# A change to a kernel

A Trainium2 kernel in raw Bass. Each change is traced through the code before it is run; then its result is given, and at the end why.

## The inputs

From the reference program:

~~~python
kernel_name = 'mk_adaln_ffn_d4_seqx_r8_2e5187'
~~~

The reference program's inputs, by name, type and shape:

~~~text
x: float32 [64, 32, 512]
cond_128: float32 [64, 128]
fside_S_0: float32 [32]
L0_cond_weight: float32 [32, 8, 9]
L0_cond_c_weight: float32 [32, 128]
L0_ffn_base_W: float32 [512, 512]
L0_ffn_gate_W: float32 [28, 512]
L0_ffn_lora_A: float32 [28, 8, 512]
L0_ffn_lora_B: float32 [28, 512, 8]
L1_cond_W0: float32 [128, 128]
L1_cond_b0: float32 [128]
L1_cond_W1: float32 [128, 128]
L1_cond_b1: float32 [128]
L1_cond_W2: float32 [128, 8]
L1_cond_b2: float32 [8]
L1_cond_weight: float32 [8, 32, 32, 1]
L1_cond_bias_k: float32 [8, 32]
L1_ffn_w: float32 [512, 512]
L1_ffn_b: float32 [512]
L2_cond_W0: float32 [128, 128]
L2_cond_b0: float32 [128]
L2_cond_W1: float32 [128, 128]
L2_cond_b1: float32 [128]
L2_cond_W2: float32 [128, 8]
L2_cond_b2: float32 [8]
L2_cond_weight: float32 [8, 32, 32, 1]
L2_cond_bias_k: float32 [8, 32]
L2_ffn_W_gate: float16 [1792, 512]
L2_ffn_W_up: float16 [1792, 512]
L2_ffn_W_down: float16 [512, 1792]
L3_cond_W0: float32 [128, 128]
L3_cond_b0: float32 [128]
L3_cond_W1: float32 [128, 128]
L3_cond_b1: float32 [128]
L3_cond_W2: float32 [128, 8]
L3_cond_b2: float32 [8]
L3_cond_weight: float32 [8, 32, 32, 1]
L3_cond_bias_k: float32 [8, 32]
L3_ffn_gate_w: float32 [513, 3]
L3_ffn_gate_b: float32 [3]
L3_ffn_w1: float32 [3, 512, 512]
L3_ffn_b1: float32 [3, 512]
L3_ffn_w2: float32 [3, 512, 512]
L3_ffn_b2: float32 [3, 512]
~~~

## The kernel

This version passes the check below. Parts that the changes do not touch are left out, as marked.

~~~python
from contextlib import ExitStack
import concourse.bass as bass
from concourse import mybir
F32 = mybir.dt.float32
F32R = mybir.dt.float32r
I32 = mybir.dt.int32
BF16 = mybir.dt.bfloat16
U32 = mybir.dt.uint32
ALU = mybir.AluOpType
ACT = mybir.ActivationFunctionType
AX = mybir.AxisListType
P = 128
BATCH, CH, D = 64, 32, 512
BPT = P // CH
TILES = BATCH // BPT
# ... lines 16 to 18 left out
KT = D // P
TAPS, CONV_GROUPS = 9, 4
PH = 4
# ... lines 22 to 24 left out
ER = E0 * RANK
HB = ER // 2
LORA_SCALE = 2.0
MIX = 8
MIXC = 132
HID = 128
COND_LAYERS = 3
AGW = CH * CH
AGB = AGW + CH
# ... lines 34 to 39 left out
FT = D // P
VIS = int(CH * 0.3)
LAG2, HSLOTS = 2, 3
SLOTS, SINGLE, EARLY = BATCH // BPT, 14, 10
# ... lines 44 to 50 left out
class Chain:
    def __init__(self, eng, sem):
        self.eng, self.sem, self.base, self.k = eng, sem, 0, 0
    def begin(self, base):
        self.base, self.k = base, 0
    def link(self, ins):
        self.k += 1
        ins.then_inc(self.sem, 1)
        self.eng.wait_ge(self.sem, self.base + self.k)
# ... lines 60 to 64 left out
def build(nc, x_rows, x_taps, cond_t, fside, cw_t, conv_w, l0_w, l0_ga, l0_lb,
          mlp_w01, mlp_w2, mlp_b01, mlp_b2, mix_w, l1_w, l1_b,
          wg, wu, wd, gate_w, gate_w_last, gate_b, w1, b1, w2, b2, out):
    with ExitStack() as ctx:
        def sb(name, shape, dt, stack=ctx):
            return stack.enter_context(nc.sbuf_tensor(name, shape, dt))
        def sem(name):
            return ctx.enter_context(nc.semaphore(name))
# ... lines 73 to 76 left out
        aggd = nc.dram_tensor("aggd", [COND_LAYERS * BATCH, AGB], F32, kind="Internal").ap()
# ... lines 78 to 95 left out
        ones = sb("ones", [P, P], F32)
# ... lines 97 to 101 left out
        with ExitStack() as st:
            conv_raw = sb("conv_raw", [P, SHIFTS, P], F32, st)
            ga_raw = sb("ga_raw", [P, KT, ER + E0], F32, st)
            w0_raw = sb("w0_raw", [P, KT, D], F32, st)
            lb_raw = sb("lb_raw", [HB, 2, D], F32, st)
            w1_raw = sb("w1_raw", [P, KT, D], F32, st)
            wq_rows = sb("wq_rows", [P, KT, D], BF16, st)
            condt = sb("condt", [P, BATCH], F32, st)
            cw4 = sb("cw4", [P, P], F32, st)
            fs4 = sb("fs4", [P, 1], F32, st)
            mw01 = sb("mw01", [P, COND_LAYERS, 2, HID], F32, st)
# ... lines 113 to 129 stand in the diff
        wur = sb("wur", [P, MT * D], F32R)
        with ExitStack() as st:
            wda = sb("wda", [P, W1_AT + 8 * D * 2], F32R, st)
        with ExitStack() as st:
# ... lines 134 to 137 left out
        with ExitStack() as st:
# ... lines 139 to 163 left out
            gah = sb("gah", [P, KT, ER + E0], F32R, st)
            gal = sb("gal", [P, KT, ER + E0], F32R, st)
            w0h = sb("w0h", [P, KT, D], F32R, st)
            w0l = sb("w0l", [P, KT, D], F32R, st)
            lbh = sb("lbh", [HB, 2, D], F32R, st)
# ... lines 169 to 206 left out
        low = sb("low", [BATCH, BATCH], F32)
# ... lines 208 to 211 left out
        rt = sb("rt", [P, 200], F32)
# ... lines 213 to 221 left out
        bank = [ctx.enter_context(nc.psum_tensor(f"bank{i}", [P, 512], F32)) for i in range(8)]
        p_cv, p_tt, p_gh, p_c1, p_qt, p_y1 = bank[0], bank[1], bank[2], bank[4], bank[5], bank[6]
        p_ga, p_ht = p_gh[:, 0:ER + E0], p_gh[0:HB, 256:512]
        p_y0 = (bank[3], bank[7])
# ... lines 226 to 232 stand in the diff
        s_m1, s_g1, s_at, s_att, s_atc, s_agc = (
            sem(f"s_{n}") for n in "m1 g1 at att atc agc".split())
        s_sw, s_wqf, s_wqr, s_wqt, s_wqc = (sem(f"s_{n}") for n in "sw wqf wqr wqt wqc".split())
        ch_set = sem("ch_set")
        d_tap, d_xin, d_st1 = ([sem(f"d_{n}{i}") for i in range(2)] for n in "tap xin st1_".split())
        (s_taph, s_tapl, s_cv, s_cvs, s_tt, s_t0h, s_t0l, s_ga, s_gd, s_ge, s_hm, s_ht, s_hth, s_htl, s_base, s_y0,
         s_x1, s_x1h, s_x1l, s_x1b, s_bdf, s_bdh, s_bdl, s_cd1, s_c1, s_qb, s_qt, s_qtc, s_y1, s_yt, s_x2) = (
            sem(f"s1_{n}") for n in ("taph tapl cv cvs tt t0h t0l ga gd ge hm ht hth htl base y0 "
                                     "x1 x1h x1l x1b bdf bdh bdl cd1 c1 qb qt qtc y1 yt x2").split())
        ch_gate, ch_q = sem("ch_gate"), sem("ch_q")
        d_xc = [sem(f"d_xc{i}") for i in range(2)]
        d_bias, d_xres, d_st = sem("d_bias"), sem("d_xres"), sem("d_st")
        s_xch, s_xclp, s_xcld, s_gf, s_gh, s_gl, s_cond, s_tf, s_th, s_tld, s_tlp, s_res, s_tr2, s_te2 = (
            sem(f"s2_{n}") for n in "xch xclp xcld gf gh gl cond tf th tld tlp res tr2 te2".split())
        d_w2, d_raw = sem("d_w2"), sem("d_raw")
        d_late = [sem(f"d_late{i}") for i in range(2)]
        s_w3, s_w4 = sem("s_w3"), sem("s_w4")
        s_gate, s_up, s_sil, s_hf, s_hh, s_hl, s_down = (sem(f"s2_{n}") for n in "gate up sil hf hh hl down".split())
        d_b1, d_b2, d_tsd, d_gsd = (sem(f"d3_{n}") for n in "b1 b2 tsd gsd".split())
        d_gb, d_out = ([sem(f"d3_{n}{i}") for i in range(2)] for n in "gb out".split())
        d_gt, d_gg = [sem(f"d3_gt{i}") for i in range(3)], [sem(f"d3_gg{i}") for i in range(4)]
        (s_k, s_x3h, s_x3l, s_c3, s_te, s_lg, s_rsum, s_dd, s_ee, s_miss, s_gates, s_cls, s_clsd, s_ranks,
         s_hot, s_perm, s_idx) = (sem(f"r_{n}") for n in ("k x3h x3l c3 te lg rsum dd ee miss gates cls clsd ranks "
                                                         "hot perm idx").split())
        (s_xt, s_xth, s_xtl, s_pre, s_s1, s_f1, s_f2, s_hw, s_tr, s_hth3, s_htl3, s_dn, s_out) = (
            sem(f"s3_{n}") for n in "xt xth xtl pre s1 f1 f2 hw tr hth htl dn out".split())
        d_end, s_prod = sem("d3_end"), sem("s3_prod")
        ch_rt, ch_b, ch_xb = sem("ch_rt"), sem("ch_b"), sem("ch_xb")
        block = ctx.enter_context(nc.Block())
        @block.sync
        def _(sp):
# ... lines 264 to 273 left out
                sp.dma_start(xd[t], xo[:, t % 2]).then_inc(d_st1[t % 2], 16)
            load_tap(0)
            sp.dma_start(condt[:], cond_t).then_inc(d_cond, 16)
# ... lines 277 to 286 stand in the diff
            sp.dma_start(b1b[:], l1_b.partition_broadcast(P)).then_inc(d_b1b, 16)
            load_tap(2)
            sp.dma_start(gwb[:], gate_w_last.partition_broadcast(P)).then_inc(d_l3, 16)
            sp.dma_start(gbb[:], gate_b.partition_broadcast(P)).then_inc(d_l3, 16)
            def store_agg(l):
                sp.wait_ge(s_agc, 3 * (l + 1))
                sp.dma_start(aggd[l * BATCH:(l + 1) * BATCH, :], aggs[:, l]).then_inc(d_agg, 16)
            def tables(l):
                sp.wait_ge(d_agg, 16 * (l + 1))
                mixed = aggd[l * BATCH:(l + 1) * BATCH, :].rearrange("(t b) n -> b t n", b=BPT)
                for b in range(BPT):
                    rows = slice(CH * b, CH * (b + 1))
                    dst = ag1[rows] if l == 0 else ag23[rows, (l - 1) * TILES:l * TILES]
                    sp.dma_start(dst, mixed[b, :, 0:AGW].rearrange("t (i o) -> i t o", i=CH)).then_inc(d_tab, 16)
                for b in range(BPT):
                    rows = slice(CH * b, CH * (b + 1))
                    sp.dma_start(bcol23[rows, (l - 1) * TILES:l * TILES] if l else bcol1[rows],
                                 mixed[b, :, AGW:AGB].rearrange("t o -> o t"),
# ... lines 305 to 316 left out
            def load_bias():
                sp.dma_start(bias23[:].rearrange("p (b o) -> p b o", o=CH),
                             aggd[BATCH:GT * BPT + BATCH, AGW:AGB].partition_broadcast(P)).then_inc(d_bias, 16)
# ... lines 320 to 389 left out
            rows = [sp.value_load(idx[CH * q:CH * q + 1, SLOTS - 1:SLOTS], min_val=0, max_val=(BATCH - 1) * CH) for q in (0, 1)]
# ... lines 391 to 393 left out
            for q, at in zip((0, 1), rows):
                sp.dma_start(out.rearrange("t p d -> (t p) d")[bass.ds(at, CH), :],
                             ob[CH * q:CH * (q + 1), (SLOTS - 1) % 2]).then_inc(d_end, 16)
            sp.wait_ge(d_end, 16 * BPT)
        @block.gpsimd
        def _(pool):
            nc.gpsimd.memset(ident[:], 0.0).then_inc(s_const, 1)
            nc.gpsimd.memset(mask4[:], 1.0).then_inc(s_const, 1)
            nc.gpsimd.memset(first[:], 0.0).then_inc(s_const, 1)
            nc.gpsimd.memset(ones[:], 1.0).then_inc(s_const, 1)
            nc.gpsimd.iota(iota[:], [[1, E0]], base=0, channel_multiplier=0,
                           allow_small_or_imprecise_dtypes=True).then_inc(s_const, 1)
            pool.wait_ge(s_const, 5)
            nc.gpsimd.affine_select(out=ident[:], in_=ident[:], compare_op=ALU.not_equal, fill=1.0, base=0,
                                    pattern=[[-1, P]], channel_multiplier=1).then_inc(s_const, 1)
            nc.gpsimd.affine_select(out=mask4[:], in_=mask4[:], compare_op=ALU.is_ge, fill=0.0, base=0,
                                    pattern=[[-CH, BPT]], channel_multiplier=1).then_inc(s_const, 1)
            nc.gpsimd.affine_select(out=first[:].rearrange("p (b c) -> p b c", c=CH),
                                    in_=first[:].rearrange("p (b c) -> p b c", c=CH), compare_op=ALU.not_equal,
                                    fill=1.0, base=0, pattern=[[-CH, BPT], [0, CH]], channel_multiplier=1).then_inc(s_const, 1)
# ... lines 414 to 420 stand in the diff
                        dst[:, n].rearrange("p (b o) -> p b o", b=BPT),
                        table[:, n:n + 1, :].to_broadcast([P, BPT, CH]),
                        mask4[:].unsqueeze(2).to_broadcast([P, BPT, CH]), ALU.mult)
                return ins
            def tap_lo(t):
                pool.wait_ge(s_taph, t + 1)
                nc.gpsimd.tensor_tensor(tapl[:], tap[:, t % 2], taph[:].bitcast(F32), ALU.subtract).then_inc(s_tapl, 1)
            def x1_lo(t):
                pool.wait_ge(s_x1h, t + 1)
                nc.gpsimd.tensor_tensor(x1l[:], x1[:], x1h[:].bitcast(F32), ALU.subtract).then_inc(s_x1l, 1)
            def diag_lo(t):
                pool.wait_ge(s_bdh, t + 1)
                nc.gpsimd.tensor_tensor(bd1l[:, t % 2], bd1f[:, t % 2], bd1h[:, t % 2].bitcast(F32),
                                        ALU.subtract).then_inc(s_bdl, 1)
# ... lines 435 to 456 left out
            def diag_rest(n):
                pool.wait_ge(s_gh, n + 1)
                nc.gpsimd.tensor_tensor(bdl[:], bdf[:], bdh[:].bitcast(F32), ALU.subtract).then_inc(s_gl, 1)
            def x_lo(c, j):
                pool.wait_ge(s_xch, c * GT + j + 1)
                nc.gpsimd.tensor_tensor(xcl[:, j % 2], xc[:, j % 2], xch[:, j % 2].bitcast(F32), ALU.subtract).then_inc(s_xclp, 1)
            def t_lo():
                for kt in (0, 2):
                    pool.wait_ge(s_th, kt + 1)
                    nc.gpsimd.tensor_tensor(tl[:, kt], tf[:, kt], th[:, kt].bitcast(F32), ALU.subtract).then_inc(s_tlp, 1)
            W2_COLS = KT * M2 // W2_CHUNKS
            def load_w2(q, matrices):
                cols = slice(q * W2_COLS, (q + 1) * W2_COLS)
                for dst, src in matrices:
                    pool.dma_start(dst[:, cols], src[:, cols]).then_inc(d_w2, 16)
            def step(t):
                x1_lo(t - 1)
                diag_lo(t - 1)
                if t + 2 < TILES:
                    tap_lo(t + 2)
# ... lines 477 to 486 left out
                if t == 2:
                    pool.wait_ge(d_agg, 16 * COND_LAYERS)
                    pool.wait_ge(s_wqt, 4)
                    pool.wait_ge(s_w0l, KT)
                    pool.wait_ge(s_gas, 2)
                    pool.wait_ge(s_lbs, 2)
                    pool.wait_ge(s_atc, 1)
# ... lines 494 to 511 stand in the diff
                nc.gpsimd.tensor_scalar(w1_raw[:, k], w1_raw[:, k], wsc[:, 2, k:k + 1], MAGIC, ALU.mult, ALU.add).then_inc(s_wqf, 1)
            x1_lo(0)
            diag_tile(0)
            diag_lo(0)
            tap_lo(3)
# ... lines 517 to 526 left out
            def split3(e):
                at = W1_AT + e * 8 * D
                for half in range(2):
                    done = 8 * e + 4 * half
                    if done:
                        pool.wait_ge(s_w3, done)
# ... lines 533 to 537 left out
                    for k in range(2):
                        hi = slice(at + (2 * half + k) * D, at + (2 * half + k + 1) * D)
                        lo = slice(hi.start + KT * D, hi.stop + KT * D)
                        pool.wait_ge(s_w3, done + k + 1)
                        nc.gpsimd.tensor_tensor(wda[:, lo], raw3[:, k], wda[:, hi].bitcast(F32), ALU.subtract).then_inc(s_w3, 1)
            LATE_W = ([("w2", n) for n in range(6)] + [x for k in range(KT) for x in (("w2", 6 + k), ("w1", k))]
                      + [("w2", 10), ("w2", 11)])
            def late_load(n):
                kind, k = LATE_W[n]
                src = w2[:, k // FT, k % FT] if kind == "w2" else w1[:, 2, k]
                pool.dma_start(raw3[:, n % 2], src).then_inc(d_late[n % 2], 16)
            def late_split(n):
# ... lines 550 to 559 left out
                nc.gpsimd.tensor_tensor(lo, raw3[:, n % 2], hi.bitcast(F32), ALU.subtract).then_inc(s_w4, 1)
# ... lines 561 to 563 left out
            def constants():
# ... lines 565 to 578 left out
                def blocks(m, op, base, step, channel):
                    view = m[:].rearrange("p (b c) -> p b c", c=CH)
                    return nc.gpsimd.affine_select(out=view, in_=view, compare_op=op, fill=0.0, base=base,
                                                   pattern=[[step, BPT], [0, CH]], channel_multiplier=channel).then_inc(s_k, 1)
                blocks(mvis, ALU.is_ge, 0, -CH, 1)
                blocks(mtxt, ALU.is_ge, -VIS, -CH, 1)
                nc.gpsimd.affine_select(out=selw[:, 60:64], in_=selw[:, 60:64], compare_op=ALU.not_equal, fill=1.0, base=0,
                                        pattern=[[-CH, BPT]], channel_multiplier=1).then_inc(s_k, 1)
                nc.gpsimd.affine_select(out=low[:], in_=low[:], compare_op=ALU.is_ge, fill=0.0, base=-1,
                                        pattern=[[1, BATCH]], channel_multiplier=-1).then_inc(s_k, 1)
# ... lines 589 to 591 left out
            def x3_lo(c, j):
                pool.wait_ge(s_x3h, c * GT + j + 1)
                nc.gpsimd.tensor_tensor(xcl[:, j % 2], xres[:, j], xch[:, j % 2].bitcast(F32), ALU.subtract).then_inc(s_x3l, 1)
# ... lines 595 to 688 left out
        def _(act):
# ... lines 690 to 694 left out
            def tap_hi(t):
                act.wait_ge(d_tap[t % 2], 16 * (t // 2 + 1))
                if t >= 1:
                    act.wait_ge(s_cv, t)
                nc.scalar.activation(taph[:], tap[:, t % 2], ACT.Copy).then_inc(s_taph, 1)
            def conv_out(t):
                act.wait_ge(s_cv, t + 1)
                if t >= 1:
                    act.wait_ge(s_tt, t)
                for b in range(BPT):
                    ins = nc.scalar.activation(cvf[:, b], p_cv[:, b * P:(b + 1) * P], ACT.Identity,
                                               bias=biasb[:, t * BPT + b:t * BPT + b + 1])
                ins.then_inc(s_cvs, 1)
            def t0_hi(t):
                act.wait_ge(s_tt, t + 1)
                if t >= 1:
                    act.wait_ge(s_base, t)
                nc.scalar.activation(t0h[:].rearrange("p a n -> p (a n)"), p_tt[:], ACT.Copy).then_inc(s_t0h, 1)
# ... lines 713 to 735 stand in the diff
            def mixed(l):
                act.wait_ge(s_att, l + 2)
                for src, c0, c1_ in ((bank[5], 0, 3), (bank[6], 3, 6), (bank[4], 6, 8)):
                    nc.scalar.activation(aggs[:, l, c0 * MIXC:c1_ * MIXC], src[0:BATCH, 0:(c1_ - c0) * MIXC], ACT.Copy).then_inc(s_agc, 1)
            def x1_hi(t):
# ... lines 741 to 743 left out
                nc.scalar.activation(x1h[:], x1[:], ACT.Copy).then_inc(s_x1h, 1)
            def diag_hi1(t):
# ... lines 746 to 748 left out
                nc.scalar.activation(bd1h[:, t % 2], bd1f[:, t % 2], ACT.Copy).then_inc(s_bdh, 1)
            def gate_exp(t):
                act.wait_ge(s_gd, t + 1)
                nc.scalar.activation(gs[:, 4:5], gs[:, 3:4], ACT.Exp).then_inc(s_ge, 1)
            def integers_t(t):
# ... lines 754 to 756 left out
                nc.scalar.activation(qt[:].rearrange("p a n -> p (a n)"), p_qt[:].bitcast(BF16)[:, 0:D],
                                     ACT.Copy).then_inc(s_qtc, 1)
            def hidden_hi(t):
# ... lines 760 to 762 left out
                nc.scalar.activation(hts[:, 0].rearrange("p b n -> p (b n)"), p_ht, ACT.Copy).then_inc(s_hth, 1)
# ... lines 764 to 770 left out
            def x_hi(c, j, k, wait_cond=True):
# ... lines 772 to 774 left out
                nc.scalar.activation(xch[:, j % 2], xc[:, j % 2], ACT.Copy).then_inc(s_xch, 1)
            def diag_hi(n):
                act.wait_ge(s_gf, n + 1)
                nc.scalar.activation(bdh[:], bdf[:], ACT.Copy).then_inc(s_gh, 1)
            def t_hi():
                for kt in range(KT):
                    act.wait_ge(s_tf, kt + 1)
                    nc.scalar.activation(th[:, kt], tf[:, kt], ACT.Copy).then_inc(s_th, 1)
            def t_hi_p(c):
                for kt in range(KT):
                    act.wait_ge(s_tr2, (c - 1) * KT + kt + 1)
                    nc.scalar.activation(th[:, kt], p_pre[kt][:], ACT.Copy).then_inc(s_th, 1)
# ... lines 787 to 797 left out
            def step(t):
                x1_hi(t - 1)
                diag_hi1(t - 1)
                gate_exp(t)
                if t + 1 < TILES:
                    conv_out(t + 1)
                if t + 2 < TILES:
                    tap_hi(t + 2)
# ... lines 806 to 812 left out
                if t + 1 < TILES:
                    t0_hi(t + 1)
                if t < TILES - 1:
# ... lines 816 to 841 stand in the diff
            conv_out(2)
            mixed(2)
            tap_hi(3)
            t0_hi(2)
# ... lines 846 to 857 left out
            def x3_hi(c, j):
# ... lines 859 to 863 left out
                nc.scalar.activation(xch[:, j % 2], xres[:, j], ACT.Copy).then_inc(s_x3h, 1)
            def x3_last_hi(k):
# ... lines 866 to 868 left out
                nc.scalar.activation(xlh[:], xres[:, GT - 1 - k], ACT.Copy).then_inc(s_x3h, 1)
# ... lines 870 to 880 left out
            def route_exp(c):
                act.wait_ge(s_dd, c + 1)
                nc.scalar.activation(rt[:, EE:EE + 8], rt[:, DD:DD + 8], ACT.Exp).then_inc(s_ee, 1)
# ... lines 884 to 889 left out
            for s in range(GROUPS):
                c = s - 1
                for m in range(MT):
# ... lines 893 to 903 left out
                    nc.scalar.activation(hh[:, m % HSLOTS], hf[:, m % 2], ACT.Copy).then_inc(s_hh, 1)
# ... lines 905 to 925 left out
            def tokens_hi(t):
# ... lines 927 to 929 left out
                nc.scalar.activation(xch[:, t % 2], bank[3][:], ACT.Copy).then_inc(s_xth, 1)
            def hidden3_hi(p):
# ... lines 932 to 934 left out
                nc.scalar.activation(hth[:, p % 2], bank[7 - p % 2][:], ACT.Copy).then_inc(s_hth3, 1)
            def functions(p):
# ... lines 937 to 942 left out
                if kind in "AB1":
                    nc.scalar.activation(f2[:, p % 2], s1[:, p % 2], ACT.Gelu).then_inc(s_f2, 1)
            def bias_products(t):
# ... lines 946 to 950 left out
                if t < SINGLE:
                    act.wait_ge(s_idx, 1 if t < EARLY else 2)
                    lacks = flags(act.value_load(meta[0:1, t:t + 1], min_val=0, max_val=2))
                    rows_ = [b2c[:, bass.ds(lacks[0] * D, D)], b2c[:, bass.ds(2 * D - lacks[1] * D, D)]]
                    gates = (GF, GS)
                else:
                    rows_, gates = [b2c[:, e * D:(e + 1) * D] for e in range(E3)], (A0, G1, G2)
                if t:
                    act.wait_ge(ch_xb, BIAS_SUMS[t])
                for dst, src, g in zip(prods, rows_, gates):
                    nc.scalar.activation(dst, src, ACT.Copy, scale=xgg[:, t % 4, g:g + 1]).then_inc(s_prod, 1)
# ... lines 962 to 985 left out
            rows = [act.value_load(idx[CH * q:CH * q + 1, SLOTS - 1:SLOTS], min_val=0, max_val=(BATCH - 1) * CH) for q in (2, 3)]
# ... lines 987 to 989 left out
            for q, at in zip((2, 3), rows):
                act.dma_start(out.rearrange("t p d -> (t p) d")[bass.ds(at, CH), :],
                              ob[CH * q:CH * (q + 1), (SLOTS - 1) % 2]).then_inc(d_end, 16)
            act.wait_ge(d_end, 16 * BPT)
        @block.vector
        def _(dve):
# ... lines 996 to 1001 stand in the diff
            v.tensor_tensor(gal[:], ga_raw[:], gah[:].bitcast(F32), ALU.subtract).then_inc(s_gas, 1)
            def t0_lo(t):
# ... lines 1004 to 1011 stand in the diff
            def softmax_one():
                dve.wait_ge(s_m1, 2 * COND_LAYERS + 2)
                dve.wait_ge(d_mlp, 64)
                logits = bank[4][0:BATCH, 0:COND_LAYERS * MIX].rearrange("p (l k) -> p l k", k=MIX)
                chain.link(v.tensor_tensor(att[:], logits, mb2[:], ALU.add))
                chain.link(v.tensor_reduce(attm[:, 0, :], att[:], AX.X, ALU.max))
                v.tensor_tensor(att[:], att[:], rows(0), ALU.subtract).then_inc(s_at, 1)
            def softmax_two():
                dve.wait_ge(s_g1, 2 * COND_LAYERS + 2)
# ... lines 1021 to 1031 stand in the diff
                dve.wait_ge(ch_gate, t * GATE_LINKS + k)
            def quant_done(t, k):
                dve.wait_ge(ch_q, t * QUANT_LINKS + k)
            def row_sum_0(t):
# ... lines 1036 to 1042 left out
            def absmax(t):
                dve.wait_ge(s_c1, t + 1)
                v.tensor_reduce(sx[:, 0:1], c1[:], AX.X, ALU.max, apply_absolute_value=True).then_inc(ch_q, 1)
# ... lines 1046 to 1051 left out
            def rounded(t):
                quant_done(t, 3)
                v.tensor_scalar(c1[:], c1[:], sx[:, 2:3], MAGIC, ALU.mult, ALU.add).then_inc(ch_q, 1)
            def integers(t):
# ... lines 1056 to 1058 left out
                v.tensor_scalar(qb[:], c1[:], MAGIC, QMAX, ALU.subtract, ALU.min).then_inc(s_qb, 1)
# ... lines 1060 to 1065 left out
            def hidden_lo(t):
                dve.wait_ge(s_hth, t + 1)
                v.tensor_tensor(hts[:, 1].rearrange("p b n -> p (b n)"), p_ht,
                                hts[:, 0].rearrange("p b n -> p (b n)").bitcast(F32), ALU.subtract).then_inc(s_htl, 1)
            def gating(t, q):
# ... lines 1071 to 1079 left out
                v.tensor_tensor(gs[:, 3:4], mx8[:, 1:2], mx8[:, 0:1], ALU.subtract).then_inc(s_gd, 1)
# ... lines 1081 to 1087 left out
            def gated(t):
# ... lines 1089 to 1102 left out
                v.tensor_tensor(hm[:].rearrange("p (e r) -> p e r", r=RANK),
                                p_ga[:, 0:ER].rearrange("p (e r) -> p e r", r=RANK),
                                g0[:, 2].unsqueeze(2).to_broadcast([P, E0, RANK]), ALU.mult).then_inc(s_hm, 1)
            def weight_scales():
                dve.wait_ge(d_w1, 16)
                chain.link(v.tensor_reduce(wsc[:, 0, :], w1_raw[:], AX.X, ALU.max, apply_absolute_value=True))
                chain.link(v.tensor_scalar(wsc[:, 1, :], wsc[:, 0, :], 1.0 / QMAX, QEPS, ALU.mult, ALU.max))
# ... lines 1110 to 1124 left out
                        v.tensor_copy(wq[:, k], bank[6 - k // 2][:].bitcast(BF16)[:, (k % 2) * D:(k % 2 + 1) * D]).then_inc(s_wqc, 1)
                if t >= 2:
                    scaled_back(t - 2)
            def weight_integers():
# ... lines 1129 to 1146 stand in the diff
            def quantised(t):
                absmax(t)
                scale(t)
                inverse(t)
                rounded(t)
                integers(t)
            def x_lo(c, tiles=(2, 3)):
                for j in tiles:
                    dve.wait_ge(s_xch, c * GT + j + 1)
                    v.tensor_tensor(xcl[:, j % 2], xc[:, j % 2], xch[:, j % 2].bitcast(F32), ALU.subtract).then_inc(s_xcld, 1)
            def t_rows():
                dve.wait_ge(s_cond, GT)
                dve.wait_ge(d_bias, 16)
                def lo(kt):
                    dve.wait_ge(s_th, kt + 1)
                    v.tensor_tensor(tl[:, kt], tf[:, kt], th[:, kt].bitcast(F32), ALU.subtract).then_inc(s_tld, 1)
# ... lines 1163 to 1167 left out
            def t_lo_p(c):
                for kt in range(KT):
                    dve.wait_ge(s_th, c * KT + kt + 1)
                    v.tensor_tensor(tl[:, kt], p_pre[kt][:], th[:, kt].bitcast(F32), ALU.subtract).then_inc(s_tld, 1)
            def residual(c, done, value):
                dve.wait_ge(done, value)
# ... lines 1174 to 1191 left out
            def logits(c, k, experts=range(E3)):
# ... lines 1193 to 1200 left out
                if E3 - 1 in experts:
                    v.tensor_reduce(rt[:, ABS + j:ABS + j + 1], tf[:, j], AX.X, ALU.add, apply_absolute_value=True).then_inc(s_lg, 1)
# ... lines 1203 to 1214 left out
            def others(c):
# ... lines 1216 to 1222 left out
                v.tensor_tensor(rt[:, DD:DD + 8].rearrange("p (q j) -> p q j", q=2),
                                rt[:, TMP + 36:TMP + 44].rearrange("p (q j) -> p q j", q=2),
                                col(TMP + 28).unsqueeze(1).to_broadcast([P, 2, GT]), ALU.subtract).then_inc(s_dd, 1)
                a0, b0, c0 = (col(LL + 12 + GT * e) for e in range(E3))
# ... lines 1227 to 1309 left out
            def indices(ph):
# ... lines 1311 to 1313 left out
                part = idf[:, 0, 0:n * BPT].rearrange("p (t q) -> p t q", q=BPT)
# ... lines 1315 to 1365 left out
            def hidden3_lo(p):
                dve.wait_ge(s_hth3, p + 1)
                v.tensor_tensor(htl[:, p % 2], bank[7 - p % 2][:], hth[:, p % 2].bitcast(F32), ALU.subtract).then_inc(s_htl3, 1)
# ... lines 1369 to 1444 left out
        def _(pe):
            mm = nc.tensor.matmul
            def conv(t):
                pe.wait_ge(s_tapl, t + 1)
                if t >= 1:
                    pe.wait_ge(s_cvs, t)
                n = 0
                for s in range(SHIFTS):
                    for w, x in parts((cvh[:, s], cvl[:, s]), (taph[:, :, s:s + P], tapl[:, :, s:s + P])):
                        last = mm(p_cv[:].rearrange("p (b n) -> p b n", b=BPT), w, x, start=(n == 0), stop=(n == 3 * SHIFTS - 1))
                        n += 1
                last.then_inc(s_cv, 1)
            def positions(t):
                pe.wait_ge(s_cvs, t + 1)
                if t >= 1:
                    pe.wait_ge(s_t0l, t)
                both = p_tt[:].rearrange("p (a b c) -> p a b c", a=PH, b=BPT)
                for b in range(BPT):
                    last = nc.tensor.transpose(both[:, :, b], cvf[:, b], ident[:])
                last.then_inc(s_tt, 1)
            def keep_busy(n):
# ... lines 1466 to 1486 stand in the diff
                    last = mm(bank[4][0:BATCH, l * MIX:(l + 1) * MIX], hid2[:, l], mw2[:, l], start=True, stop=True)
                last.then_inc(s_m1, 1)
# ... lines 1489 to 1505 stand in the diff
                for k in range(PH):
                    if ready:
                        pe.wait_ge(ready, k + 1)
                    for x, w in ((t0h, weights[0]), (t0h, weights[1]), (t0l, weights[0])):
                        last = mm(dst, x[:, k], w[:, k, :], start=(n == 0), stop=(stop and n == 3 * PH - 1),
# ... lines 1511 to 1513 left out
            def router(t):
                pe.wait_ge(s_t0l, t + 1)
                if t == 0:
                    pe.wait_ge(s_gas, 2)
                else:
                    pe.wait_ge(s_htl, t)
                features(p_ga, (gah, gal), True).then_inc(s_ga, 1)
            def base(t):
                if t >= 2:
                    pe.wait_ge(s_x1, t - 1)
                features(p_y0[t % 2][:], (w0h, w0l), False, None if t else s_w0l).then_inc(s_base, 1)
            def hidden(t):
                pe.wait_ge(s_hm, t + 1)
                if t >= 1:
                    pe.wait_ge(s_htl, t)
                for b in range(2):
                    last = nc.tensor.transpose(p_ht[:, b * P:(b + 1) * P], hm[:, b * HB:(b + 1) * HB], ident[:])
                last.then_inc(s_ht, 1)
            def lora(t):
                pe.wait_ge(s_htl, t + 1)
                if t == 0:
                    pe.wait_ge(s_lbs, 2)
                for b in range(2):
                    for n, (x, w) in enumerate(parts((hts[:, 0, b], hts[:, 1, b]), (lbh[:, b], lbl[:, b]))):
                        last = mm(p_y0[t % 2][:], x, w, start=False, stop=(b == 1 and n == 2), skip_group_check=True)
                last.then_inc(s_y0, 1)
# ... lines 1540 to 1558 left out
            def linear1(t):
# ... lines 1560 to 1562 left out
                for k in range(KT):
                    last = mm(p_y1[:], qt[:, k], wq[:, k], start=(k == 0), stop=(k == KT - 1))
                last.then_inc(s_y1, 1)
            def weights_t():
                pe.wait_ge(s_wqr, KT)
                pe.wait_ge(s_agc, 9)
                for k in range(KT):
                    for o in range(KT):
                        last = nc.tensor.transpose(bank[6 - k // 2][:].bitcast(BF16)[:, (k % 2) * D + o * P:(k % 2) * D + (o + 1) * P],
                                                   wq_rows[:, o, k * P:(k + 1) * P], identb[:])
# ... lines 1573 to 1580 stand in the diff
                    conv(t + 1)
                if t == 1:
                    mixed(2)
# ... lines 1584 to 1595 stand in the diff
                if t == 1:
                    weights_t()
# ... lines 1598 to 1604 stand in the diff
                for j in tiles:
                    if j < 2:
                        pe.wait_ge(s_xclp, j + 1)
                    else:
                        pe.wait_ge(s_xcld, j - 1)
                    for kt in (0, 1, 3, 2):
                        if j == 0 and kt == 2 and last_tile:
                            pe.wait_ge(s_htl, TILES)
                        cols = slice(kt * P, (kt + 1) * P)
                        xp = (xch[:, j % 2, cols], xcl[:, j % 2, cols])
                        for n, (x, w) in enumerate(parts(xp, (bdh[:, j], bdl[:, j]))):
                            last = mm(p_pre[kt][:, j * P:(j + 1) * P], x, w, start=(n == 0), stop=(n == 2))
# ... lines 1617 to 1683 left out
            def router_sums(c):
# ... lines 1685 to 1688 left out
                mm(ps[:, 32:44], first[:], rt[:, LL:LL + 12], start=True, stop=True).then_inc(s_rsum, 1)
# ... lines 1690 to 1850 left out
def kernel(**inputs):
# ... lines 1852 to 1866 left out
    for s in range(PH):
        for j in range(SHIFTS):
            for p in range(PH):
                if 0 <= PH * j + s - p < TAPS:
                    for g in range(CONV_GROUPS):
                        o = slice(g * gc, (g + 1) * gc)
                        conv_w[s, o, j, p, o] = w[o, :, PH * j + s - p].T
    lora_a = v["L0_ffn_lora_A"].reshape(ER, D)
    names = [f"L{l}_cond_" for l in (1, 2, 3)]
    host = {
        "x_rows": v["x"].reshape(TILES, P, D),
        "x_taps": x_taps,
        "cond_t": v["cond_128"].T,
        "fside": _np.tile(v["fside_S_0"], PH).reshape(P, 1),
        "cw_t": _np.tile(v["L0_cond_c_weight"].T, (1, PH)),
        "conv_w": conv_w.reshape(P, SHIFTS, P),
        "l0_w": v["L0_ffn_base_W"].reshape(D, P, PH).transpose(1, 2, 0),
        "l0_ga": _np.concatenate([lora_a, v["L0_ffn_gate_W"]]).reshape(ER + E0, P, PH).transpose(1, 2, 0),
        "l0_lb": v["L0_ffn_lora_B"].transpose(0, 2, 1).reshape(2, HB, D).transpose(1, 0, 2),
        "mlp_w01": _np.stack([_np.stack([v[n + "W0"], v[n + "W1"]], 1) for n in names], 1),
        "mlp_w2": _np.stack([v[n + "W2"] for n in names], 1),
        "mlp_b01": _np.stack([_np.stack([v[n + "b0"], v[n + "b1"]], 1) for n in names], 1),
        "mlp_b2": _np.stack([v[n + "b2"] for n in names]),
# ... lines 1890 to 1896 stand in the diff
        "wu": by_unit(v["L2_ffn_W_up"]),
        "wd": tiled(v["L2_ffn_W_down"].T).reshape(P, MT * D),
        "gate_w": v["L3_ffn_gate_w"][:D].T,
        "gate_w_last": v["L3_ffn_gate_w"][D],
        "gate_b": v["L3_ffn_gate_b"],
        "w1": v["L3_ffn_w1"].reshape(E3, KT, P, D).transpose(2, 0, 1, 3),
        "b1": v["L3_ffn_b1"],
# ... lines 1904 to 1909 stand in the diff
        a = _np.ascontiguousarray(host[name])
        arrays[f"in_{name}_dram"] = a
        args.append(nc.dram_tensor(f"in_{name}_dram", a.shape, _mybir.dt.from_np(a.dtype), kind="ExternalInput").ap())
# ... lines 1913 to 1915 left out
    return r.results[0]["out_0_dram"].reshape(BATCH, CH, D)
~~~

## The check

Each version is built for the chip and then run in the instruction-level simulator with its race detector on. The run must end, and the outputs must be finite and agree with the reference within bounds. A version can fail by a data race, a semaphore race, a deadlock, NaN or inf, wrong values, a read of memory that it has not written, or a refusal by the build. The simulator fills memory that was never written with NaN and refuses most reads of bytes that still belong to an earlier tile.

## Change 1, to the kernel above

~~~diff
--- before.py
+++ after.py
@@ -113,17 +113,18 @@
             mw2 = sb("mw2", [P, COND_LAYERS, MIX], F32, st)
             mb01 = sb("mb01", [P, COND_LAYERS, 2], F32, st)
             mb2 = sb("mb2", [BATCH, COND_LAYERS, MIX], F32, st)
-            mixr = sb("mixr", [BATCH, COND_LAYERS, MIXC], F32, st)
-            mixh = sb("mixh", [BATCH, COND_LAYERS, MIXC], F32R, st)
-            mixl = sb("mixl", [BATCH, COND_LAYERS, MIXC], F32R, st)
-            mix3 = sb("mix3", [3 * MIX, AGB // MIXC, COND_LAYERS, MIXC], F32R, st)
+            mixr = sb("mixr", [3 * CH, COND_LAYERS, 3 * MIXC], F32, st)
+            mixh = sb("mixh", [3 * CH, COND_LAYERS, 3 * MIXC], F32R, st)
+            mix3 = sb("mix3", [3 * CH, COND_LAYERS, 3 * MIXC], F32R, st)
+            minus = sb("minus", [3 * CH, 3 * MIX], F32, st)
+            minus1 = sb("minus1", [3 * CH, 1], F32, st)
             hid1 = sb("hid1", [P, COND_LAYERS, BATCH], F32, st)
             hid2 = sb("hid2", [P, COND_LAYERS, BATCH], F32, st)
             att = sb("att", [BATCH, COND_LAYERS, MIX], F32, st)
             atte = sb("atte", [BATCH, COND_LAYERS, MIX], F32, st)
             attm = sb("attm", [BATCH, 3, COND_LAYERS], F32, st)
-            att3 = sb("att3", [BATCH, COND_LAYERS, 3, MIX], F32R, st)
-            attt = sb("attt", [3 * MIX, COND_LAYERS, BATCH], F32R, st)
+            att3 = sb("att3", [BATCH, COND_LAYERS, 3, CH], F32R, st)
+            attt = sb("attt", [3 * CH, COND_LAYERS, BATCH], F32R, st)
             aggs = sb("aggs", [BATCH, COND_LAYERS, AGB], F32, st)
             wsc = sb("wsc", [P, 3, KT], F32, st)
         wgr = sb("wgr", [P, MT * D], F32R)
@@ -226,7 +227,7 @@
         p_acc, p_pre = bank[4:8], bank[0:4]
         d_cond, d_mlp, d_mix, d_conv, d_ga, d_w0, d_lb, d_w1, d_l3 = (
             sem(f"d_{n}") for n in "cond mlp mix conv ga w0 lb w1 l3".split())
-        s_mix, d_mst = sem("s_mix"), sem("d_mst")
+        s_mix, s_w0p = sem("s_mix"), sem("s_w0p")
         d_sw, d_swb, d_agg, d_tab, d_b1b = (sem(f"d_{n}") for n in "sw swb agg tab b1b".split())
         s_const, s_junk = sem("s_const"), sem("s_junk")
         s_cvw, s_gas, s_w0s, s_w0l, s_lbs = (sem(f"s_{n}") for n in "cvw gas w0s w0l lbs".split())
@@ -277,10 +278,11 @@
             sp.dma_start(cw4[:], cw_t).then_inc(d_cond, 16)
             sp.dma_start(fs4[:], fside).then_inc(d_cond, 16)
             sp.dma_start(ga_raw[:], l0_ga).then_inc(d_ga, 16)
-            sp.dma_start(mixr[:], mix_w).then_inc(d_mix, 16)
+            sp.dma_start(mixr[:, 0], mix_w[:, 0]).then_inc(d_mix, 16)
             sp.dma_start(w0_raw[:], l0_w).then_inc(d_w0, 16)
             load_tap(1)
             sp.dma_start(lb_raw[:], l0_lb).then_inc(d_lb, 16)
+            sp.dma_start(mixr[:, 1:], mix_w[:, 1:]).then_inc(d_mix, 16)
             load_xin(0)
             sp.dma_start(w1_raw[:], l1_w).then_inc(d_w1, 16)
             load_xin(1)
@@ -414,7 +416,11 @@
             pool.wait_ge(s_const, 8)
             nc.gpsimd.affine_select(out=mask4[:], in_=mask4[:], compare_op=ALU.is_ge, fill=0.0, base=CH - 1,
                                     pattern=[[CH, BPT]], channel_multiplier=-1).then_inc(s_const, 1)
-            pool.wait_ge(s_const, 9)
+            nc.gpsimd.memset(minus[:], 0.0).then_inc(s_const, 1)
+            pool.wait_ge(s_const, 10)
+            nc.gpsimd.affine_select(out=minus[:].rearrange("p (g k) -> p g k", k=MIX),
+                                    in_=minus[:].rearrange("p (g k) -> p g k", k=MIX), compare_op=ALU.not_equal,
+                                    fill=-1.0, base=-MIX, pattern=[[-CH, 3], [-1, MIX]], channel_multiplier=1).then_inc(s_const, 1)
             def block_diag(dst, table):
                 for n in range(dst.shape[1]):
                     ins = nc.gpsimd.tensor_tensor(
@@ -494,18 +500,20 @@
                 load_w2((t - 2) // 2, ((wgr, wg), (wur, wu)) if t % 2 else ((wda, wd),))
                 x_after_1(t - 2)
             tap_lo(0)
-            def stack_rows(r, part):
-                pool.dma_start(mix3[r * MIX:(r + 1) * MIX].rearrange("k c l n -> k c (l n)"),
-                               part.rearrange("q l n -> q (l n)")).then_inc(d_mst, 16)
+            def rounded(dst, src, done):
+                nc.gpsimd.tensor_scalar(dst, src, 1.0, 1.0, ALU.mult, ALU.mult).then_inc(done, 1)
+            pool.wait_ge(d_ga, 16)
+            rounded(gah[:], ga_raw[:], s_gas)
             pool.wait_ge(d_mix, 16)
-            nc.gpsimd.tensor_scalar(mixh[:], mixr[:], 1.0, 1.0, ALU.mult, ALU.mult).then_inc(s_mix, 1)
-            pool.wait_ge(s_mix, 1)
-            stack_rows(0, mixh[:])
-            stack_rows(2, mixh[:])
+            rounded(mixh[:, 0], mixr[:, 0], s_mix)
+            tap_lo(1)
+            pool.wait_ge(d_w0, 16)
+            rounded(w0h[:, 2], w0_raw[:, 2], s_w0p)
+            rounded(w0h[:, 3], w0_raw[:, 3], s_w0p)
             pool.wait_ge(s_mix, 2)
-            stack_rows(1, mixl[:])
-            tap_lo(1)
-            pool.wait_ge(s_lbs, 2)
+            pool.wait_ge(s_hm, 1)
+            pool.wait_ge(d_mix, 32)
+            rounded(mixh[:, 1:], mixr[:, 1:], s_mix)
             tap_lo(2)
             pool.wait_ge(s_sw, 1)
             for k in range(KT):
@@ -713,23 +721,23 @@
             tap_hi(0)
             act.wait_ge(d_conv, 16)
             nc.scalar.activation(cvh[:], conv_raw[:], ACT.Copy).then_inc(s_cvw, 1)
+            act.wait_ge(s_const, 4)
+            nc.scalar.activation(rt[:, 192:193], ones[:, 0:1], ACT.Gelu)
             act.wait_ge(s_m1, 1)
             act.wait_ge(d_cond, 48)
             nc.scalar.activation(biasb[:], bank[7][:, 0:BATCH], ACT.Identity, bias=fs4[:]).then_inc(s_g1, 1)
+            act.wait_ge(s_g1, 1)
+            conv_out(0)
             act.wait_ge(d_mlp, 64)
             act.wait_ge(s_m1, COND_LAYERS + 1)
             for l in range(COND_LAYERS):
                 nc.scalar.activation(hid1[:, l], bank[5][:, l * BATCH:(l + 1) * BATCH], ACT.Gelu,
                                      bias=mb01[:, l, 0:1]).then_inc(s_g1, 1)
-            act.wait_ge(d_ga, 16)
-            nc.scalar.activation(gah[:], ga_raw[:], ACT.Copy).then_inc(s_gas, 1)
-            act.wait_ge(s_g1, 1)
-            conv_out(0)
+            t0_hi(0)
             act.wait_ge(s_m1, 2 * COND_LAYERS + 1)
             for l in range(COND_LAYERS):
                 nc.scalar.activation(hid2[:, l], bank[6][:, l * BATCH:(l + 1) * BATCH], ACT.Gelu,
                                      bias=mb01[:, l, 1:2]).then_inc(s_g1, 1)
-            t0_hi(0)
             tap_hi(1)
             def w0_hi(k):
                 nc.scalar.activation(w0h[:, k], w0_raw[:, k], ACT.Copy).then_inc(s_w0s, 1)
@@ -816,26 +824,24 @@
                     mixed1(t - 1)
                 if t == 9:
                     diag_hi(0)
+            act.wait_ge(s_at, 1)
+            nc.scalar.activation(atte[:], att[:], ACT.Exp).then_inc(s_g1, 1)
             act.wait_ge(d_w0, 16)
             w0_hi(0)
+            gate_exp(0)
             w0_hi(1)
-            act.wait_ge(s_at, 1)
-            nc.scalar.activation(atte[:], att[:], ACT.Exp).then_inc(s_g1, 1)
-            gate_exp(0)
-            w0_hi(2)
-            w0_hi(3)
-            act.wait_ge(d_lb, 16)
-            nc.scalar.activation(lbh[:], lb_raw[:], ACT.Copy).then_inc(s_lbs, 1)
             conv_out(1)
             act.wait_ge(s_const, 9)
             nc.scalar.activation(identb[:], ident[:], ACT.Copy).then_inc(s_atc, 1)
             act.wait_ge(s_att, 1)
-            nc.scalar.activation(attt[:].rearrange("k l b -> k (l b)"), bank[5][0:3 * MIX, 0:COND_LAYERS * BATCH],
+            nc.scalar.activation(attt[:].rearrange("k l b -> k (l b)"), bank[5][0:3 * CH, 0:COND_LAYERS * BATCH],
                                  ACT.Copy).then_inc(s_atc, 1)
+            act.wait_ge(d_lb, 16)
+            nc.scalar.activation(lbh[:], lb_raw[:], ACT.Copy).then_inc(s_lbs, 1)
             t0_hi(1)
-            tap_hi(2)
             hidden_hi(0)
             mixed(0)
+            tap_hi(2)
             mixed(1)
             gate_exp(1)
             x1_hi(0)
@@ -996,6 +1002,9 @@
             v = nc.vector
             chain = Chain(dve, ch_set)
             v.memset(junk[:], 1.0).then_inc(s_junk, 1)
+            v.memset(att3[:], 0.0)
+            dve.wait_ge(s_const, 11)
+            chain.link(v.tensor_reduce(minus1[:], minus[:], AX.X, ALU.add))
             dve.wait_ge(s_cvw, 1)
             v.tensor_tensor(cvl[:], conv_raw[:], cvh[:].bitcast(F32), ALU.subtract).then_inc(s_cvw, 1)
             dve.wait_ge(s_gas, 1)
@@ -1004,8 +1013,11 @@
                 dve.wait_ge(s_t0h, t + 1)
                 v.tensor_tensor(t0l[:].rearrange("p a n -> p (a n)"), p_tt[:], t0h[:].rearrange("p a n -> p (a n)").bitcast(F32),
                                 ALU.subtract).then_inc(s_t0l, 1)
-            dve.wait_ge(s_mix, 1)
-            v.tensor_tensor(mixl[:], mixr[:], mixh[:].bitcast(F32), ALU.subtract).then_inc(s_mix, 1)
+            def mix_rows(part, done):
+                dve.wait_ge(s_mix, done)
+                v.scalar_tensor_tensor(mix3[:, part], mixh[:, part].bitcast(F32), minus1[:], mixr[:, part], ALU.mult,
+                                       ALU.add).then_inc(s_mix, 1)
+            mix_rows(slice(0, 1), 1)
             t0_lo(0)
             def rows(n):
                 return attm[:, n, :].unsqueeze(2).to_broadcast([BATCH, COND_LAYERS, MIX])
@@ -1021,11 +1033,16 @@
                 chain.link(v.tensor_reduce(attm[:, 1, :], atte[:], AX.X, ALU.add))
                 chain.link(v.reciprocal(attm[:, 2, :], attm[:, 1, :]))
                 chain.link(v.tensor_tensor(att[:], atte[:], rows(2), ALU.mult))
-                chain.link(v.tensor_copy(att3[:, :, 0], att[:]))
-                v.tensor_copy(att3[:, :, 1], att3[:, :, 0].bitcast(F32))
-                v.tensor_tensor(att3[:, :, 2], att[:], att3[:, :, 0].bitcast(F32), ALU.subtract).then_inc(s_at, 1)
+                every = att[:].unsqueeze(2).to_broadcast([BATCH, COND_LAYERS, 3, MIX])
+                chain.link(v.tensor_copy(att3[:, :, :, 0:MIX], every))
+                v.tensor_copy(att3[:, :, :, MIX:2 * MIX], every)
+                v.tensor_tensor(att3[:, :, :, 2 * MIX:3 * MIX], every, att3[:, :, :, 0:MIX].bitcast(F32),
+                                ALU.subtract).then_inc(s_at, 1)
             def w0_lo(k):
-                dve.wait_ge(s_w0s, k + 1)
+                if k < 2:
+                    dve.wait_ge(s_w0s, k + 1)
+                else:
+                    dve.wait_ge(s_w0p, k - 1)
                 v.tensor_tensor(w0l[:, k], w0_raw[:, k], w0h[:, k].bitcast(F32), ALU.subtract).then_inc(s_w0l, 1)
             GATE_LINKS, QUANT_LINKS = 9, 4
             def gate_done(t, k):
@@ -1129,18 +1146,17 @@
                 for k in range(KT):
                     dve.wait_ge(s_wqf, k + 1)
                     v.tensor_scalar(wq_rows[:, k], w1_raw[:, k], MAGIC, QMAX, ALU.subtract, ALU.min).then_inc(s_wqr, 1)
-            w0_lo(0)
-            w0_lo(1)
             softmax_one()
+            softmax_two()
             gating(0, None)
-            softmax_two()
-            w0_lo(2)
-            w0_lo(3)
+            for k in range(KT):
+                w0_lo(k)
             gated(0)
             dve.wait_ge(s_lbs, 1)
             v.tensor_tensor(lbl[:], lb_raw[:], lbh[:].bitcast(F32), ALU.subtract).then_inc(s_lbs, 1)
             hidden_lo(0)
             t0_lo(1)
+            mix_rows(slice(1, COND_LAYERS), 3)
             weight_scales()
             for t in range(1, TILES):
                 step(t)
@@ -1466,21 +1482,21 @@
                 for _ in range(n):
                     mm(bank[3][:], junk[:].bitcast(BF16)[:, 0:P], junk[:].bitcast(BF16)[:, 0:512], start=True, stop=True)
             pe.wait_ge(s_junk, 1)
-            keep_busy(15)
+            keep_busy(14)
+            pe.wait_ge(s_cvw, 2)
+            conv(0)
             pe.wait_ge(d_cond, 48)
             mm(bank[7][:, 0:BATCH], cw4[:], condt[:], start=True, stop=True).then_inc(s_m1, 1)
             pe.wait_ge(d_mlp, 64)
             for l in range(COND_LAYERS):
                 mm(bank[5][:, l * BATCH:(l + 1) * BATCH], mw01[:, l, 0], condt[:], start=True, stop=True).then_inc(s_m1, 1)
-            pe.wait_ge(s_cvw, 2)
-            conv(0)
+            keep_busy(4)
+            pe.wait_ge(s_const, 9)
+            positions(0)
             pe.wait_ge(s_g1, COND_LAYERS + 1)
             for l in range(COND_LAYERS):
                 mm(bank[6][:, l * BATCH:(l + 1) * BATCH], mw01[:, l, 1], hid1[:, l], start=True, stop=True).then_inc(s_m1, 1)
             keep_busy(4)
-            pe.wait_ge(s_const, 9)
-            positions(0)
-            keep_busy(5)
             def scores():
                 pe.wait_ge(s_g1, 2 * COND_LAYERS + 1)
                 for l in range(COND_LAYERS):
@@ -1489,17 +1505,17 @@
             def mixing_weights():
                 pe.wait_ge(s_at, 2)
                 for l in range(COND_LAYERS):
-                    last = nc.tensor.transpose(bank[5][0:3 * MIX, l * BATCH:(l + 1) * BATCH],
+                    last = nc.tensor.transpose(bank[5][0:3 * CH, l * BATCH:(l + 1) * BATCH],
                                                att3[:, l].rearrange("b r k -> b (r k)").bitcast(F32), ident[0:BATCH, 0:BATCH])
                 last.then_inc(s_att, 1)
             def mixed(l):
-                pe.wait_ge(d_mst, 48)
+                pe.wait_ge(s_mix, 2 if l == 0 else 4)
                 pe.wait_ge(s_atc, 2)
                 if l > 0:
                     pe.wait_ge(s_agc, 3 * l)
-                for dst, c0, c1_ in ((bank[5], 0, 3), (bank[6], 3, 6), (bank[4], 6, 8)):
-                    last = mm(dst[0:BATCH, 0:(c1_ - c0) * MIXC].rearrange("b (c n) -> b c n", n=MIXC), attt[:, l],
-                              mix3[:, c0:c1_, l], start=True, stop=True)
+                for g, (dst, n) in enumerate(((bank[5], 3), (bank[6], 3), (bank[4], 2))):
+                    rows_ = slice(g * CH, g * CH + 3 * MIX)
+                    last = mm(dst[0:BATCH, 0:n * MIXC], attt[rows_, l], mix3[rows_, l, 0:n * MIXC], start=True, stop=True)
                 last.then_inc(s_att, 1)
             def features(dst, weights, stop, ready=None):
                 n = 0
@@ -1573,8 +1589,6 @@
                     last.then_inc(s_wqt, 1)
             def step(t):
                 router(t)
-                if t == 0:
-                    scores()
                 if t == 1:
                     mixed(1)
                 if t + 1 < TILES:
@@ -1584,12 +1598,8 @@
                 base(t)
                 if t >= 2:
                     integers_t(t - 2)
-                if t == 0:
-                    mixing_weights()
                 if t + 1 < TILES:
                     positions(t + 1)
-                if t == 0:
-                    mixed(0)
                 hidden(t)
                 if t >= 1:
                     mix1(t - 1)
@@ -1598,7 +1608,17 @@
                 if t >= 2:
                     linear1(t - 2)
                 lora(t)
-            for t in range(TILES - 1):
+            scores()
+            keep_busy(3)
+            router(0)
+            conv(1)
+            mixing_weights()
+            base(0)
+            positions(1)
+            mixed(0)
+            hidden(0)
+            lora(0)
+            for t in range(1, TILES - 1):
                 step(t)
             def cond(tiles, last_tile=False):
                 pe.wait_ge(s_gl, 1)
@@ -1890,7 +1910,7 @@
         "mix_w": _np.concatenate([
             _np.stack([v[n + "weight"][..., 0].transpose(0, 2, 1).reshape(MIX, AGW) for n in names], 1),
             _np.stack([v[n + "bias_k"] for n in names], 1)], 2).reshape(
-                MIX, COND_LAYERS, AGB // MIXC, MIXC).swapaxes(1, 2).reshape(BATCH, COND_LAYERS, MIXC),
+                MIX, COND_LAYERS, AGB),
         "l1_w": tiled(v["L1_ffn_w"]),
         "l1_b": v["L1_ffn_b"],
         "wg": by_unit(v["L2_ffn_W_gate"]),
@@ -1904,6 +1924,13 @@
         "w2": v["L3_ffn_w2"].reshape(E3, FT, P, D).transpose(2, 0, 1, 3),
         "b2": v["L3_ffn_b2"],
     }
+    rows = host["mix_w"]
+    host["mix_w"] = _np.zeros((3, CH, COND_LAYERS, 3 * MIXC), rows.dtype)
+    for g in range(3):
+        part = rows[:, :, 3 * g * MIXC:3 * (g + 1) * MIXC]
+        for r in range(3):
+            host["mix_w"][g, r * MIX:(r + 1) * MIX, :, :part.shape[2]] = part
+    host["mix_w"] = host["mix_w"].reshape(3 * CH, COND_LAYERS, 3 * MIXC)
     nc = _bacc.Bacc("TRN2", target_bir_lowering=False, num_devices=1)
     arrays, args = {}, []
     for name in _ORDER:
~~~

### Trace

1. The diff in order.
 - SBUF: mixr, mixh and mix3 become [96,3,396]; mixl goes; minus [96,24] and minus1 [96,1] appear; att3 becomes [64,3,3,32] and attt [96,3,64].
 - Semaphores: d_mst goes, s_w0p is new.
 - SP: the single mixr load becomes two loads, both on d_mix.
 - Pool: minus is built (s_const 10, 11); stack_rows goes; gah, mixh and w0h[2..3] are rounded there; the wait on s_lbs 2 goes.
 - ACT: a Gelu goes into rt[:,192:193]; conv_out(0), t0_hi(0), Exp, lbh and tap_hi(2) move.
 - DVE: att3 memset, minus1, mix_rows, reordered softmax and w0_lo.
 - PE: conv(0) and positions(0) are earlier; step 0 is unrolled; mixed uses three row groups.
 - Host: mix_w is replicated to [96,3,396].

2. Do the new contents give the same mixing sum? minus is filled where p - 8 - 32g - k = 0, so p = 32g+8+k holds -1. Its row sum is -1 on rows 8-15 of each group of 32 and 0 elsewhere. mix3 = mixh*minus1 + mixr then holds the low part in the middle rows and the F32R-rounded value in the others. att3 holds high, high, low at columns 32g + 8r + k. The products are hi·hi, hi·lo and lo·hi, as intended. AGB is 1024+32 = 1056; groups take 396, 396 and 264 columns, and the host pads the last. Closed by this arithmetic.

3. Are the new matmul operands legal? rows_ is 0:24, 32:56 and 64:88, starting on row groups 0, 32 and 64. Outputs go to banks 5, 6 and 4, at most 396 fp32, below 512. The Trainium skill's PSUM page warns about different row tiles writing one bank; here the three row tiles have three banks, and mixed(l>0) waits `s_agc, 3 * l`. The transpose of att3[:, l] is 64 by 96 into bank5[0:96], and attt reads those 96 rows. Columns 24 to 31 of each group are written by the memset first. Closed.

4. Does the pool's added `pool.wait_ge(s_hm, 1)` make a cycle? Before it the pool issues gah, mixh[:,0], tap_lo(1) and w0h[2], w0h[3]. gated(0) on DVE needs router(0), gate_exp(0) and w0_lo(0..3). router(0) needs s_gas 2 and t0_lo(0); w0_lo(2) and w0_lo(3) need s_w0p 1 and 2, already issued. gate_exp(0) stands before w0_hi(1) on ACT, after w0_hi(0). No link needs anything behind the pool's wait. lbh on ACT waits for s_att 1, from mixing_weights, which needs s_at 2, from softmax_two, which needs s_g1 8, from Exp. That chain also ends. Later, mixed(1) needs s_mix 4; DVE adds it after t0_lo(1), which follows t0_hi(1), positions(1) and conv_out(1). No cycle shows.

5. Do the early counts still work? s_m1: 1, then 4, then 7, then 8 by scores. s_g1: bias 1, hid1 4, hid2 7, Exp 8. ACT adds a wait on s_g1 1 before conv_out(0) reads biasb. PE issues positions(0) before the s_g1 4 wait, and ACT needs s_cv 1 for conv_out(0), supplied by conv(0) ahead of it. s_const: mask4's last select is 9, memset of minus is 10, its select waits for 10 and gives 11, which DVE awaits. s_mix goes pool 1, DVE 2, pool 3, DVE 4, each producer after waiting for the previous value. Closed.

6. Is the Gelu write into rt safe? `rt` is a context-wide tensor whose address may share bytes with closed stacks; the allocations between and the columns used are left out, so nothing firm follows. ones is awaited through s_const 4, which follows the fourth memset.

7. Who meets `pool.wait_ge(d_mix, 16)`? SP issues `sp.dma_start(mixr[:, 0], mix_w[:, 0]).then_inc(d_mix, 16)`, then w0_raw, load_tap(1), lb_raw, then `sp.dma_start(mixr[:, 1:], mix_w[:, 1:]).then_inc(d_mix, 16)`. Does SP wait between them for the first load? The printed lines hold no wait; load_tap's body is left out, but a wait there on d_mix would be foreign to its task. Nothing on SP between the two loads depends on the pool having passed d_mix 16.

8. Consequence: both loads can be in flight on d_mix together. The Trainium skill's DMA page says a DMA's 16 counts come as single increments from engines finishing independently, that DMAs issued from one engine do not complete in issue order, and that two in-flight DMAs sharing one semaphore can let a threshold pass before the first has landed. The slowest dim is 96 rows, so both use 16 engines. With, say, 12 counts from the first load and 4 from the second, d_mix is 16 while some rows of mixr[:,0] are missing; the pool would then round bytes not yet written.

9. Do other semaphores of the kernel escape this? d_mlp is awaited only at 64: the total of all its loads. d_tap, d_xin and d_st1 are pairs by parity, one semaphore per slot, and for the threshold of 16 on d_agg, tables(0) waits between the first two stores. The old kernel had a single load on d_mix with the wait at 16, so it was exact. The new intermediate threshold of 16 out of 32 is different in kind. The later `wait_ge(d_mix, 32)` is a total and is sound.

10. Removed waits: the d_mst 48 wait went with its DMAs, replaced by s_mix 2 or 4. The s_lbs 2 wait ahead of tap_lo(2) went; tap_lo(2) keeps its own s_taph 3 wait. Nothing further fails there.

11. Weighing: arithmetic, operands and the wait graph hold. The fault met first is the d_mix wait at 16, which increments of two unordered loads can meet. It is a property of the program on every schedule, so a race detector should report it; a data race on mixr[:,0] is only its possible consequence. The forecast is a semaphore race.

Verdict before the run: it fails with a semaphore race (chance of passing: 10 in 100).

### Result

The version was refused by the build.

~~~text
AssertionError: memset: ap has dtype dt.float32r, which MEMSET cannot write (the compiler back end fails NEFF generation with NCC_IXCG864, an ISA check); memset a float32 bitcast of the access pattern instead, ap.bitcast(dt.float32), which fills it with the constant's float32 bits (a float32r matmul truncates the low 12 mantissa bits of whatever the tile holds)
  line 1941, in kernel: build(nc, *args, out)
  line 1000, in build: @block.vector
  line 1005, in _: v.memset(att3[:], 0.0)
~~~

## Trying a fix

The message refuses a memset whose access pattern is float32r and names `v.memset(att3[:], 0.0)` in the vector block. The change adds that line, and `att3` is declared `F32R`. Steps 1 and 3 count on the memset for columns 24 to 31 of each group without testing its dtype. A repair must still zero the whole tile, since the transpose reads all 96 columns; a float32 bitcast writes the same bytes. The change's other memset writes `minus`, an `F32` tile.

The refusal came before any run, so step 8's fault remains: the second `mixr` load's increments are ordered neither after the pool's wait for 16 on `d_mix` nor after the first load's increments. A wait on SP before the second load supplies that order without another semaphore.

~~~diff
--- before.py
+++ after.py
@@ -283,4 +283,5 @@
             load_tap(1)
             sp.dma_start(lb_raw[:], l0_lb).then_inc(d_lb, 16)
+            sp.wait_ge(d_mix, 16)
             sp.dma_start(mixr[:, 1:], mix_w[:, 1:]).then_inc(d_mix, 16)
             load_xin(0)
@@ -1003,5 +1004,5 @@
             chain = Chain(dve, ch_set)
             v.memset(junk[:], 1.0).then_inc(s_junk, 1)
-            v.memset(att3[:], 0.0)
+            v.memset(att3[:].bitcast(F32), 0.0)
             dve.wait_ge(s_const, 11)
             chain.link(v.tensor_reduce(minus1[:], minus[:], AX.X, ALU.add))
~~~

The bitcast gives the memset a legal dtype, and the transpose already reads `att3` as F32. The later link on `minus1` orders the memset before the copies. On `d_mix`, the second load's increments now follow the first load's 16; that load was issued earlier on SP, so the wait closes no cycle. No count or space changes. What remains is a fault hidden by the refusal, chiefly the Gelu write into `rt`, whose placement is left out. Chance of passing: 77 in 100.

The patched version passed the check.

The build accepts the patched version and its simulated run passes; it was not run on a chip. The bitcast cures the refusal and gives up nothing. Two sentences before the patch say too much: the copies and the subtraction write columns 0 to 23 of each group, so a repair need only write columns 24 to 31 before the transpose, not zero the whole tile; and step 1 only lists the memset, while step 3 counts on it. The wait on SP supplies the missing order on `d_mix`, but gives up the overlap of the two `mixr` loads and holds back SP's later loads; a semaphore for the second load would spare that. No run tested this hunk alone, so the race is not proven.

## Why change 1 failed

The rule comes from the message, not from the trace: MEMSET may not write that dtype, and the builder asserts this while the kernel is being traced, before any schedule exists. Before the change the tile had no unused columns: its three parts filled it by copy and subtraction, so it needed no memset.

On a chip. The build refuses this version, so no program exists and nothing reaches a chip.

The trace in hindsight. Step 3 went wrong. It relied on the memset ("Columns 24 to 31 of each group are written by the memset first. Closed.") and tested only which bytes it writes, assuming that a memset may write any dtype. The `F32R` declaration showed the unusual operand.

Steps 7, 8 and 11 argue a second fault, which the refusal kept from being run. On the printed lines the rule for such waits bears them out, though the body of `load_tap`, which runs between the two loads, is left out: an increment that a wait does not count races when it is ordered neither after the wait nor after the increments counted. The patched version orders the second load's increments after the first's. Step 11 ranked this fault first without asking whether the build would accept every new instruction; its statement that the operands hold is false for the memset's operand, and the forecast semaphore race was not the outcome. Step 5 is also wrong that ACT adds a wait on `s_g1` 1: the diff moves that wait together with `conv_out(0)`.

Step 10 says the pool's removed `s_lbs` wait left nothing failing; the refused build could not test that, but the patched version does not restore the wait and still passes the check.

To carry over. When a change adds a memset or gives a memset's tile another dtype, check the dtype of the access pattern it is given as well as the bytes it covers: the message here shows that a float32r pattern is refused and a float32 bitcast of it is the accepted form.
